# A change to a kernel

A Trainium2 kernel in raw Bass for eight cores. Each change is traced through the code before it is run; then its result is given, and at the end why.

## The inputs

From the reference program:

~~~python
kernel_name = 'mk_xattn_seq_d2_seqx_r8_94ce6d'
~~~

The reference program's inputs, by name, type and shape, before any split over the cores:

~~~text
x: float32 [4, 256, 256]
ctx_2048: float32 [4, 256, 256]
mask_BxS2_bf1: bool [4, 256]
L0_xattn_Wq: float32 [256, 256]
L0_xattn_Wk: float32 [256, 256]
L0_xattn_Wv: float32 [256, 256]
L0_xattn_Wo: float32 [256, 256]
L0_xattn_ln_gamma: float32 [256]
L0_xattn_ln_beta: float32 [256]
L0_xattn_gate: float32 [1]
L1_xattn_ln1_scale: float32 [256]
L1_xattn_ln1_offset: float32 [256]
L1_xattn_wq1: float32 [256, 2048]
L1_xattn_bq1: float32 [2048]
L1_xattn_wk1: float32 [256, 2048]
L1_xattn_bk1: float32 [2048]
L1_xattn_wv1: float32 [256, 2048]
L1_xattn_bv1: float32 [2048]
L1_xattn_wo1: float32 [2048, 256]
L1_xattn_bo1: float32 [256]
L1_xattn_bias_k1: float32 [1, 1, 16, 128]
L1_xattn_bias_v1: float32 [1, 1, 16, 128]
L1_xattn_ln2_scale: float32 [256]
L1_xattn_ln2_offset: float32 [256]
L1_xattn_wq2: float32 [256, 2048]
L1_xattn_bq2: float32 [2048]
L1_xattn_wk2: float32 [256, 2048]
L1_xattn_bk2: float32 [2048]
L1_xattn_wv2: float32 [256, 2048]
L1_xattn_bv2: float32 [2048]
L1_xattn_wo2: float32 [2048, 256]
L1_xattn_bo2: float32 [256]
L1_xattn_bias_k2: float32 [1, 1, 16, 128]
L1_xattn_bias_v2: float32 [1, 1, 16, 128]
L1_xattn_ln_mlp_scale: float32 [256]
L1_xattn_ln_mlp_offset: float32 [256]
L1_xattn_w_fc1: float32 [256, 1024]
L1_xattn_b_fc1: float32 [1024]
L1_xattn_w_fc2: float32 [1024, 256]
L1_xattn_b_fc2: float32 [256]
~~~

## The kernel

This version passes the check below. Parts that the changes do not touch are left out, as marked.

~~~python
from contextlib import ExitStack
import numpy as np
import concourse.bass as bass
from concourse import mybir
from concourse.alu_op_type import AluOpType as ALU
ACT = mybir.ActivationFunctionType
F32 = mybir.dt.float32
F32R = mybir.dt.float32r
U8 = mybir.dt.uint8
AX_X = mybir.AxisListType.X
P = 128
CORES = 8
BATCH, SEQ, HID = 4, 256, 256
QH = BATCH * SEQ // CORES // P
assert QH == 1
KT = HID // P
TT = SEQ // P
HEADS = 16
EPS = 1e-5
HD0 = HID // HEADS
SLOT0 = 32
HT0 = P // HD0
G0_PAIR = SLOT0 // HD0
HG0 = P // SLOT0
NG0 = HEADS // HG0
SCALE0 = float(HD0) ** -0.5
LAYERS = 2
HD = 128
SCALE = float(HD) ** -0.5
QUAD = 4
QW = QUAD * HD
QUADS = LAYERS * HEADS // QUAD
LQ = HEADS // QUAD
PAIRS = LAYERS * HEADS // 2
LP = HEADS // 2
TOK = SEQ + 1
KW = SEQ + 2
FF = 1024
FT = FF // P
WARM_UP = 10
VSLOTS = 4
PT_SLOTS = 4
WSLOTS = 2
W2_AT, W2_PARTS = 10, 4
C_LN = 0
NORMS = 4
C_GATE = C_LN + NORMS * 2 * KT
C_B1 = C_GATE + 1
C_OWN = C_B1 + FT
C_BQ = C_OWN + G0_PAIR
C_BK = C_BQ + LAYERS * HEADS
C_BIASK = C_BK + LAYERS * HEADS
C_BIASV = C_BIASK + LAYERS * HEADS
C_END = C_BIASV + LAYERS * HEADS
G0 = HEADS // 2
V, K, Q, A = "V", "K", "Q", "A"
GATED_FILL = {1: [(V, 0, 0)], 2: [(V, 0, 1)], 3: [(K, 0)], 4: [(K, 1)], 5: [(V, 1, 0)], 6: [(V, 1, 1)], 7: [(K, 2)],
              8: [(K, 3)], 9: [(V, 2, 0)]}
END_FILL = [
    {"transposes": [], "values": [(V, 2, 1)], "output": [(V, 3, 0), (V, 3, 1)], "norm": [(K, 4)], "queries": [(K, 5)]},
    {"transposes": [(K, 10)], "values": [(V, 5, 1)], "output": [(V, 6, 0), (K, 11)], "norm": [(K, 12)],
     "queries": [(K, 13)]},
]
STEP_FILL = {
    0: [(K, 6)], 1: [(K, 7)], 2: [(K, 8)], 3: [], 4: [(K, 9)], 5: [(V, 4, 0)], 6: [(V, 4, 1)], 7: [(V, 5, 0)],
    8: [(V, 6, 1)], 9: [], 10: [], 11: [], 12: [(K, 14)], 13: [(K, 15)], 14: [(V, 7, 0)], 15: [(V, 7, 1)],
}
B = "B"
GATED_AT = -(G0 + 3)
ACT_HI = {-12: [(V, 0, 0), (V, 0, 1)], -11: [(K, 0, 0)], -10: [(K, 0, 1)], -9: [(V, 1, 0)], -8: [(V, 1, 1)],
          -7: [(K, 1, 0), (K, 1, 1)], -6: [(V, 2, 0), (V, 2, 1)], -5: [(K, 2, 0), (K, 2, 1)],
          -4: [(V, 3, 0)], -3: [(V, 3, 1)], -1: [(K, 3, 0), (K, 3, 1)],
          0: [(K, 4, 0), (K, 4, 1)], 1: [(V, 4, 0)], 2: [(V, 4, 1)], 3: [(V, 5, 0), (V, 5, 1)],
          4: [(K, 5, 0), (K, 5, 1)], 5: [(K, 6, 0), (K, 6, 1)], 6: [(V, 6, 0), (V, 6, 1)],
          8: [(K, 7, 0)], 9: [(K, 7, 1)], 10: [(V, 7, 0)], 11: [(V, 7, 1)]}
POOL_LO = {-12: [(V, 0, 1), (B, 0)], -11: [(K, 0, 0)], -10: [(K, 0, 1)], -9: [(V, 1, 0)],
           -8: [(V, 1, 1), (B, 1)], -7: [(K, 1, 0), (K, 1, 1)], -6: [(V, 2, 0), (V, 2, 1)],
           -5: [(K, 2, 0), (K, 2, 1), (B, 2)], -4: [(V, 3, 0)], -3: [(V, 3, 1), (B, 3)], -1: [(K, 3, 0), (K, 3, 1)],
           0: [(K, 4, 0), (K, 4, 1)], 1: [(V, 4, 0), (B, 4)], 2: [(V, 4, 1)], 3: [(V, 5, 0), (V, 5, 1)],
           4: [(K, 5, 0), (K, 5, 1), (B, 5)], 5: [(K, 6, 0), (K, 6, 1)], 6: [(V, 6, 0), (V, 6, 1), (B, 6)],
           8: [(K, 7, 0)], 9: [(K, 7, 1)], 10: [(V, 7, 0)], 11: [(V, 7, 1), (B, 7)]}
def projection_order():
    order = ["Q0", "LN0", "K0"]
    for k in range(G0 + 2):
        order += GATED_FILL.get(k, [])
    for l in range(LAYERS):
        first, end = l * LP, END_FILL[l]
        order += end["transposes"] + end["values"] + end["output"] + end["norm"]
        order += [(Q, first)] + end["queries"] + [(Q, first + 1)]
        for p in range(first, first + LP):
            order += STEP_FILL[p]
            if p + 2 < first + LP:
                order.append((Q, p + 2))
    order += [(A, PAIRS - 1)] + [("F", i) for i in range(FT // 2)]
    return order
RING = projection_order()
RING_AT = {item: i for i, item in enumerate(RING)}
RING_BANKS = 3
def build_program(nc, x_rows, x_t, ctx_rows, ctx_t, mask_rows, cols, ident_in, w0q, w0k, w0v, w0o,
                  wv, wk, wq, wo, bv_rows, out_rows, w1, w2, out):
    with ExitStack() as ctx:
        def sb(name, shape, dt=F32, on=ctx):
            return on.enter_context(nc.sbuf_tensor(name, shape, dt))
        def sem(name):
            return ctx.enter_context(nc.semaphore(name))
        sc = ctx.enter_context(nc.psum_tensor("sc", [P, 2, 512], F32))
        pt_ps = ctx.enter_context(nc.psum_tensor("pt_ps", [P, 512], F32))
        a_ps = ctx.enter_context(nc.psum_tensor("a_ps", [P, 512], F32))
        o_ps = ctx.enter_context(nc.psum_tensor("o_ps", [P, 512], F32))
        ring = [ctx.enter_context(nc.psum_tensor(f"ring{i}", [P, 512], F32)) for i in range(RING_BANKS)]
        def ring_bank(item):
            return ring[RING_AT[item] % RING_BANKS]
        prm = sb("prm", [P, C_END])
        ident = sb("ident", [P, P])
        x = sb("x", [P, HID])
        xb = sb("xb", [P, HID])
        xn = sb("xn", [P, HID])
        zero, eps = sb("zero", [P, P]), sb("eps", [P, 1])
        hT = sb("hT", [P, KT, P])
        rows_b = sb("rows_b", [P, LAYERS + 1, HID])
        ln_st, ln_mv = sb("ln_st", [P, TT, 6]), sb("ln_mv", [P, TT, 2])
        ln_sd, ln_rstd = sb("ln_sd", [P, TT]), sb("ln_rstd", [P, TT])
        ct_raw = sb("ct_raw", [P, KT, SEQ])
        ctxH, ctxL = sb("ctxH", [P, KT, SEQ], F32R), sb("ctxL", [P, KT, SEQ], F32R)
        unread = sb("unread", [P, 2 * NORMS])
        nb, sm, rs = sb("nb", [P, 2, 2]), sb("sm", [P, 2, 2]), sb("rs", [P, 2, 2])
        pr = sb("pr", [P, 2, 2, KW])
        pt = sb("pt", [P, PT_SLOTS, 512])
        wv_raw, wk_raw, wq_raw = [sb(n, [P, 2, KT * QW]) for n in ("wv_raw", "wk_raw", "wq_raw")]
        wo_raw = sb("wo_raw", [P, QUAD * HID])
        wvH, wvL = sb("wvH", [P, WSLOTS, KT, QW], F32R), sb("wvL", [P, WSLOTS, KT, QW], F32R)
        wkH, wkL = sb("wkH", [P, WSLOTS, KT, QW], F32R), sb("wkL", [P, WSLOTS, KT, QW], F32R)
        woH, woL = sb("woH", [P, 2, QUAD, HID], F32R), sb("woL", [P, 2, QUAD, HID], F32R)
        bv_b = sb("bv_b", [P, 2, 2, QW])
        beta = sb("beta", [P, 2, QW])
        kb_d = sb("kb_d", [P, LAYERS * HEADS])
        kb_s = sb("kb_s", [P, LAYERS * HEADS])
        kbH, kbL = sb("kbH", [P, LAYERS * HEADS], F32R), sb("kbL", [P, LAYERS * HEADS], F32R)
        qH, qL = sb("qH", [P, 2, 2, P], F32R), sb("qL", [P, 2, 2, P], F32R)
        kH, kL = sb("kH", [P, VSLOTS, QUAD, KW], F32R), sb("kL", [P, VSLOTS, QUAD, KW], F32R)
        v = sb("v", [P, VSLOTS, TT, QW])
        a_last = sb("a_last", [P, 2, P])
        aH, aL = sb("aH", [P, 2, 2, P], F32R), sb("aL", [P, 2, 2, P], F32R)
        gated = ctx.enter_context(ExitStack())
        rows_in = gated.enter_context(ExitStack())
        c_rows, c_n = sb("c_rows", [P, TT, HID], F32, rows_in), sb("c_n", [P, TT, HID], F32, rows_in)
        rows_in.close()
        s0 = sb("s0", [P, 2, 2, SEQ], F32, gated)
        xt_raw = sb("xt_raw", [P, KT, P], F32, gated)
        anT = sb("anT", [P, KT, SEQ], F32, gated)
        w0q_s, w0k_s, w0v_s = [sb(n, [P, KT, HID], F32, gated) for n in ("w0q_s", "w0k_s", "w0v_s")]
        w0o_s = sb("w0o_s", [P, NG0, HID], F32, gated)
        q0mH, q0mL = [sb(n, [P, G0_PAIR, KT * P], F32R, gated) for n in ("q0mH", "q0mL")]
        k0H, k0L = [sb(n, [P, KT, SEQ], F32R, gated) for n in ("k0H", "k0L")]
        v0p = sb("v0p", [P, TT, HEADS, SLOT0], F32, gated)
        mask8, maskb = sb("mask8", [P, SEQ], U8, gated), sb("maskb", [P, SEQ], F32, gated)
        a0 = sb("a0", [P, NG0, P], F32, gated)
        gated.close()
        w1_s = sb("w1_s", [P, KT, FF])
        w2_s, w2H, w2L = sb("w2_s", [P, FT, HID]), sb("w2H", [P, FT, HID], F32R), sb("w2L", [P, FT, HID], F32R)
        gel = wq_raw[:, 0].rearrange("p (f q) -> p f q", q=P)
        gelH, gelL = [t[:, 0].rearrange("p k (f q) -> p (k f) q", q=P) for t in (wvH, wvL)]
        res = sb("res", [P, HID])
        d_crows = [sem(f"d_crows{t}") for t in range(TT)]
        d_xt, d_w0q, d_prm, d_ident, d_w0k, d_w0v, d_w0o = [
            sem("d_" + n) for n in ("xt", "w0q", "prm", "ident", "w0k", "w0v", "w0o")]
        d_ct, d_mask, d_x, d_rows, d_w1, d_w2, d_out = [
            sem("d_" + n) for n in ("ct", "mask", "x", "rows", "w1", "w2", "out")]
        d_wv, d_wk, d_wq, d_bv = [[sem(f"d_{n}{i}") for i in range(2)] for n in ("wv", "wk", "wq", "bv")]
        d_wo = [sem(f"d_wo{h}") for h in range(2)]
        c_hi, c_lo = sem("c_hi"), sem("c_lo")
        wv_hi, wv_lo, wk_hi, wk_lo = [
            [sem(f"{n}{i}") for i in range(WSLOTS)] for n in ("wv_hi", "wv_lo", "wk_hi", "wk_lo")]
        wo_hi, wo_lo = sem("wo_hi"), sem("wo_lo")
        beta_done, kb_diff, kb_scaled, kb_hi, kb_lo, kb_in = [
            sem(n) for n in ("beta_done", "kb_diff", "kb_scaled", "kb_hi", "kb_lo", "kb_in")]
        ln_stat, ln_agg, ln_dev, ln_rs, ln_xn, ln_tr, ln_aff = [
            sem(n) for n in ("ln_stat", "ln_agg", "ln_dev", "ln_rs", "ln_xn", "ln_tr", "ln_aff")]
        consts = sem("consts")
        q0_mm, q0m_hi, q0m_lo, k0_mm, k0_hi, k0_lo, v0_mm, v0_zero, v0_cp = [
            sem(n) for n in ("q0_mm", "q0m_hi", "q0m_lo", "k0_mm", "k0_hi", "k0_lo",
                             "v0_mm", "v0_zero", "v0_cp")]
        mask_s, mask_ready, gate_t, a0_cp, o0_mm = [
            sem(n) for n in ("mask_s", "mask_ready", "gate_t", "a0_cp", "o0_mm")]
        s_mm, s_max, s_exp, s_rs, s_norm, t_mm, pt_cp, pv_mm = [
            sem(n) for n in ("s_mm", "s_max", "s_exp", "s_rs", "s_norm", "t_mm", "pt_cp", "pv_mm")]
        a_hi, a_lo, o_mm, x_add, xb_add = [sem(n) for n in ("a_hi", "a_lo", "o_mm", "x_add", "xb_add")]
        q_mm, q_hi, q_lo, k_mm, k_hi, k_lo, v_mm, v_add = [
            sem(n) for n in ("q_mm", "q_hi", "q_lo", "k_mm", "k_hi", "k_lo", "v_mm", "v_add")]
        f1_mm, f1_gelu, w2_hi, w2_lo, gel_hi, gel_lo, f2_mm, f2_add = [
            sem(n) for n in ("f1_mm", "f1_gelu", "w2_hi", "w2_lo", "gel_hi", "gel_lo", "f2_mm", "f2_add")]
        as_f32 = lambda ap: ap.bitcast(F32)
        def w2_part(tile, i):
            f = FT // W2_PARTS
            return tile[:, i * f:(i + 1) * f, :]
        def context_bank(kt):
            return (ring_bank("LN0"), pt_ps)[kt]
        def gated_head(k, h):
            return k // 2 * HG0 + k % 2 + 2 * h
        def three_passes(pe, dst, lhs, rhs, first, last):
            pe.matmul(dst, lhs[0], rhs[0], start=first, stop=False)
            pe.matmul(dst, lhs[0], rhs[1], start=False, stop=False)
            return pe.matmul(dst, lhs[1], rhs[0], start=False, stop=last)
        def released(item):
            if item == "Q0":
                return q0m_lo, G0_PAIR
            if item == "LN0":
                return ln_aff, KT
            if item == "K0":
                return k0_lo, KT
            if item[0] == A:
                return a_hi, 2 * PAIRS
            if item[0] == "F":
                return f1_gelu, 2 * item[1] + 2
            if item[0] == V:
                return v_add, item[1] * TT + item[2] + 1
            return (k_lo, item[1] + 1) if item[0] == K else (q_lo, 2 * item[1] + 2)
        def split_count(n, halves):
            return n // WSLOTS * 2 + halves
        def heads_bank(p, h):
            hh = h if p == PAIRS - 1 else p % 2 * 2 + h
            return (ring_bank((A, p)) if p == PAIRS - 1 else a_ps)[:, hh * P:(hh + 1) * P]
        def half(ap, h):
            return ap[:, h * 512:(h + 1) * 512]
        def flat(ap):
            return ap.rearrange("p a b -> p (a b)")
        block = ctx.enter_context(nc.Block())
        @block.sync
        def _(sp):
            def load_wv(n):
                if n >= 2:
                    sp.wait_ge(wv_hi[(n - 2) % WSLOTS], split_count(n - 2, 2))
                    sp.wait_ge(wv_lo[(n - 2) % WSLOTS], split_count(n - 2, 2))
                sp.dma_start(wv_raw[:, n % 2, :], wv[n]).then_inc(d_wv[n % 2], 16)
            def load_wk(n):
                if n >= 2:
                    sp.wait_ge(wk_hi[(n - 2) % WSLOTS], split_count(n - 2, 2))
                    sp.wait_ge(wk_lo[(n - 2) % WSLOTS], split_count(n - 2, 2))
                sp.dma_start(wk_raw[:, n % 2, :], wk[n]).then_inc(d_wk[n % 2], 16)
            def load_bv(n):
                if n >= 2:
                    sp.wait_ge(beta_done, n - 1)
                src = bv_rows[n]
                sp.dma_start(flat(bv_b[:, n % 2]), bass.AP(tensor=src.tensor, offset=src.offset,
                                                           ap=[[0, P], [1, 2 * QW]])).then_inc(d_bv[n % 2], 16)
            def load_wq(n):
                if n >= 2:
                    sp.wait_ge(q_mm, 2 * (n - 2) + 2)
                sp.dma_start(wq_raw[:, n % 2, :], wq[n]).then_inc(d_wq[n % 2], 16)
            def load_wo(n, h):
                if n >= 1:
                    sp.wait_ge(wo_hi, 2 * n + h - 1)
                    sp.wait_ge(wo_lo, 2 * n + h - 1)
                sp.dma_start(half(wo_raw, h), half(wo[n], h)).then_inc(d_wo[h], 16)
            def load_w1():
                sp.wait_ge(x_add, 1)
                sp.dma_start(flat(w1_s[:, :, :]), w1).then_inc(d_w1, 16)
            def load_w2():
                sp.wait_ge(x_add, 1)
                sp.dma_start(flat(w2_s[:, :, :]), w2).then_inc(d_w2, 16)
            for t in range(TT):
                sp.dma_start(c_rows[:, t, :], ctx_rows[:, t * HID:(t + 1) * HID]).then_inc(d_crows[t], 16)
            sp.dma_start(ident[:, :], ident_in).then_inc(d_ident, 16)
            sp.dma_start(prm[:, :], cols).then_inc(d_prm, 16)
            sp.dma_start(flat(xt_raw[:, :, :]), x_t).then_inc(d_xt, 16)
            sp.dma_start(flat(w0q_s[:, :, :]), w0q).then_inc(d_w0q, 16)
            sp.dma_start(flat(w0k_s[:, :, :]), w0k).then_inc(d_w0k, 16)
            sp.dma_start(mask8[:, :], mask_rows).then_inc(d_mask, 16)
            sp.dma_start(flat(w0v_s[:, :, :]), w0v).then_inc(d_w0v, 16)
            sp.dma_start(flat(ct_raw[:, :, :]), ctx_t).then_inc(d_ct, 16)
            load_wv(0)
            load_wk(0)
            load_bv(0)
            load_wv(1)
            load_bv(1)
            load_wk(1)
            sp.dma_start(flat(w0o_s[:, :, :]), w0o).then_inc(d_w0o, 16)
            sp.dma_start(x[:, :], x_rows).then_inc(d_x, 16)
            sp.dma_start(flat(rows_b[:, :, :]), bass.AP(tensor=out_rows.tensor, offset=out_rows.offset,
                                                        ap=[[0, P], [1, (LAYERS + 1) * HID]])).then_inc(d_rows, 16)
            done_at = {item[:2]: step for step in sorted(POOL_LO) for item in POOL_LO[step]}
            later = [(2 * (n - 1) + h, load_wo, n, h) for n in range(1, QUADS) for h in range(2)]
            for n in range(2, QUADS):
                later += [(done_at[V, n - 2], load_wv, n), (done_at[B, n - 2], load_bv, n),
                          (done_at[K, n - 2], load_wk, n), (2 * (n - 2) - 1, load_wq, n)]
            later += [(-8, load_wq, 0), (-6, load_wq, 1), (-5, load_wo, 0, 0), (-5, load_wo, 0, 1)]
            later += [(5, load_w2), (7, load_w1)]
            for step, load, *quad in sorted(later, key=lambda entry: entry[0]):
                load(*quad)
            sp.wait_ge(f2_add, 1)
            sp.dma_start(out, res[:, :]).then_inc(d_out, 16)
            sp.wait_ge(d_out, 16)
        @block.tensor
        def _(pe):
            def take_bank(item):
                i = RING_AT[item]
                if i >= RING_BANKS:
                    pe.wait_ge(*released(RING[i - RING_BANKS]))
                return ring_bank(item)
            def norm_transposes(i):
                pe.wait_ge(ln_xn, TT + i)
                for kt in range(KT):
                    mm = pe.transpose(pt_ps[:, kt * P:(kt + 1) * P], xn[:, kt * P:(kt + 1) * P], ident[:, :])
                mm.then_inc(ln_tr, 1)
            def project_v(n, tt):
                dst = take_bank((V, n, tt))
                pe.wait_ge(wv_lo[n % WSLOTS], split_count(n, 2))
                for kt in range(KT):
                    t = slice(tt * P, (tt + 1) * P)
                    w = n % WSLOTS
                    mm = three_passes(pe, dst[:, :], (ctxH[:, kt, t], ctxL[:, kt, t]),
                                      (wvH[:, w, kt, :], wvL[:, w, kt, :]), kt == 0, kt == KT - 1)
                mm.then_inc(v_mm, 1)
            def project_k(p):
                dst = take_bank((K, p))
                n = p // 2
                pe.wait_ge(wk_lo[n % WSLOTS], split_count(n, 2))
                for h in range(2):
                    for kt in range(KT):
                        c = (p % 2 * 2 + h) * HD
                        mm = three_passes(pe, dst[:, h * SEQ:(h + 1) * SEQ],
                                          (wkH[:, n % WSLOTS, kt, c:c + HD], wkL[:, n % WSLOTS, kt, c:c + HD]),
                                          (ctxH[:, kt, :], ctxL[:, kt, :]), kt == 0, kt == KT - 1)
                mm.then_inc(k_mm, 1)
            def project_q(p):
                dst = take_bank((Q, p))
                n = p // 2
                pe.wait_ge(d_wq[n % 2], 16 * (n // 2 + 1))
                pe.wait_ge(ln_aff, KT * (p // LP + 2))
                for h in range(2):
                    for kt in range(KT):
                        c = kt * QW + (p % 2 * 2 + h) * HD
                        mm = pe.matmul(dst[:, h * P:(h + 1) * P], wq_raw[:, n % 2, c:c + HD], hT[:, kt, :],
                                       start=kt == 0, stop=kt == KT - 1)
                mm.then_inc(q_mm, 1)
            def fill(items):
                for item in items:
                    if item[0] == V:
                        project_v(*item[1:])
                    else:
                        project_k(*item[1:])
            def keep_warm(products):
                for _ in range(products):
                    pe.matmul(sc[:, 0, 0:P], zero[:, :], zero[:, :], start=True, stop=True)
# ... lines 345 to 360 left out
            def gated_keys(t):
                if t == 0:
                    pe.wait_ge(d_w0k, 16)
                    pe.wait_ge(ln_aff, KT)
                else:
                    pe.wait_ge(k0_lo, t)
                for kt in range(KT):
                    mm = pe.matmul(ring_bank("K0")[:, t * SEQ:(t + 1) * SEQ], w0k_s[:, kt, t * P:(t + 1) * P],
                                   anT[:, kt, :], start=kt == 0, stop=kt == KT - 1)
                mm.then_inc(k0_mm, 1)
            def gated_rows():
                dst = a_ps
                pe.wait_ge(d_w0v, 16)
                for tt in range(TT):
                    for kt in range(KT):
                        mm = pe.matmul(dst[:, tt * HID:(tt + 1) * HID], anT[:, kt, tt * P:(tt + 1) * P],
                                       w0v_s[:, kt, :], start=kt == 0, stop=kt == KT - 1)
                mm.then_inc(v0_mm, 1)
            def transposes(s):
                pe.wait_ge(s_norm, s + 1)
                if s >= 1:
                    pe.wait_ge(pt_cp, s)
                for h in range(2):
                    for tt in range(TT):
                        c = (h * TT + tt) * P
                        mm = pe.transpose(pt_ps[:, c:c + P], pr[:, s % 2, h, tt * P:(tt + 1) * P], ident[:, :])
                mm.then_inc(t_mm, 1)
            def gated_scores(k):
# ... lines 389 to 395 left out
                for i, (q0, k0) in enumerate(passes):
                    for h in range(2):
                        r = gated_head(k, h) % HT0 // G0_PAIR * SLOT0
                        mm = pe.matmul(sc[:, h, 0:SEQ], q0[r:r + SLOT0, k % G0_PAIR, t * P:(t + 1) * P],
                                       k0[r:r + SLOT0, t, :], start=i == 0, stop=i == len(passes) - 1)
                mm.then_inc(s_mm, 1)
# ... lines 402 to 415 left out
            def gated_output(g):
                if g == 0:
                    pe.wait_ge(d_w0o, 16)
                pe.wait_ge(a0_cp, g + 1)
                mm = pe.matmul(o_ps[:, 0:HID], a0[:, g, :], w0o_s[:, g, :], start=g == 0, stop=g == NG0 - 1)
                if g == NG0 - 1:
                    mm.then_inc(o0_mm, 1)
# ... lines 423 to 440 left out
            def scores(p):
# ... lines 442 to 449 left out
                for h in range(2):
                    hh = p % 2 * 2 + h
                    mm = three_passes(pe, sc[:, h, 0:KW], (qH[:, p % 2, h, :], qL[:, p % 2, h, :]),
                                      (kH[:, n % VSLOTS, hh, :], kL[:, n % VSLOTS, hh, :]), True, True)
                mm.then_inc(s_mm, 1)
# ... lines 455 to 548 left out
            pe.wait_ge(xb_add, LAYERS + 1)
            for f in range(FT):
                pe.wait_ge(gel_lo, f // 2 + 1)
                mm = three_passes(pe, o_ps[:, 0:HID], (gelH[:, f, :], gelL[:, f, :]), (w2H[:, f, :], w2L[:, f, :]),
                                  f == 0, f == FT - 1)
            mm.then_inc(f2_mm, 1)
        @block.scalar
        def _(act):
            def norm_affine(i, kt, dst, src):
                act.wait_ge(ln_tr, i + 1)
                c = C_LN + i * 2 * KT + kt
                act.activation(dst, src, ACT.Identity, bias=prm[:, c + KT:c + KT + 1],
                               scale=prm[:, c:c + 1]).then_inc(ln_aff, 1)
            def gated_keys_hi(t):
                act.wait_ge(k0_mm, t + 1)
                act.activation(k0H[:, t, :], ring_bank("K0")[:, t * SEQ:(t + 1) * SEQ], ACT.Copy).then_inc(k0_hi, 1)
            def load_table(func, i):
                act.activation(unread[:, i:i + 1], eps[:, :], func)
            def norm_deviation(i):
                tiles = TT if i == 0 else 1
                act.wait_ge(ln_agg, TT + i)
                act.activation(ln_sd[:, 0:tiles], ln_mv[:, 0:tiles, 1], ACT.Sqrt,
                               bias=eps[:, :]).then_inc(ln_dev, 1)
            def splits_hi(step):
                for kind, n, h in ACT_HI.get(step, []):
                    raw, hi, loaded, done, used = {
                        V: (wv_raw, wvH, d_wv, wv_hi, v_mm), K: (wk_raw, wkH, d_wk, wk_hi, k_mm)}[kind]
                    act.wait_ge(loaded[n % 2], 16 * (n // 2 + 1))
                    if n >= WSLOTS:
                        act.wait_ge(used, 2 * (n - WSLOTS) + 2)
                    act.activation(half(flat(hi[:, n % WSLOTS]), h), half(raw[:, n % 2, :], h),
                                   ACT.Copy).then_inc(done[n % WSLOTS], 1)
            def exponentials(s, src, scale, width):
                act.wait_ge(s_max, s + 1)
                if s >= 2:
                    act.wait_ge(t_mm, s - 1)
                    act.wait_ge(s_rs, s - 1)
                for h in range(2):
                    e = act.activation(pr[:, s % 2, h, 0:width], src[:, h, 0:width], ACT.Exp,
                                       bias=nb[:, s % 2, h:h + 1], scale=scale, accum_out=sm[:, s % 2, h:h + 1])
                e.then_inc(s_exp, 1)
            def copy_transposed(s):
                act.wait_ge(t_mm, s + 1)
                if s >= PT_SLOTS:
                    act.wait_ge(pv_mm, s - PT_SLOTS + 1)
                act.activation(pt[:, s % PT_SLOTS, :], pt_ps[:, :], ACT.Copy).then_inc(pt_cp, 1)
            def key_hi(p):
                act.wait_ge(k_mm, p + 1)
                n = p // 2
                if n >= VSLOTS:
                    act.wait_ge(s_mm, G0 + 2 * (n - VSLOTS) + 2)
                act.activation(kH[:, n % VSLOTS, p % 2 * 2:p % 2 * 2 + 2, 0:SEQ],
                               ring_bank((K, p))[:, :].rearrange("p (h t) -> p h t", h=2),
                               ACT.Copy, scale=SCALE).then_inc(k_hi, 1)
            def query_hi(p):
                act.wait_ge(q_mm, p + 1)
                if p >= 2:
                    act.wait_ge(s_mm, G0 + p - 1)
                for h in range(2):
                    c = C_BQ + 2 * p + h
                    act.activation(qH[:, p % 2, h, :], ring_bank((Q, p))[:, h * P:(h + 1) * P], ACT.Identity,
                                   bias=prm[:, c:c + 1]).then_inc(q_hi, 1)
            def values_hi(p):
                act.wait_ge(pv_mm, G0 + p + 1)
                if p >= 2:
                    act.wait_ge(o_mm, p - 1)
                for h in range(2):
                    c = C_BIASV + 2 * p + h
                    dst = aH[:, p % 2, h, :] if p < PAIRS - 1 else a_last[:, h, :]
                    act.activation(dst, heads_bank(p, h), ACT.Identity, bias=prm[:, c:c + 1]).then_inc(a_hi, 1)
            def fill_hi(items):
                for item in items:
                    if item[0] == K:
                        key_hi(item[1])
            act.wait_ge(consts, 2)
            load_table(ACT.Sqrt, 0)
            norm_deviation(0)
            load_table(ACT.Exp, 1)
            act.wait_ge(d_prm, 16)
            act.activation(prm[:, C_GATE:C_GATE + 1], prm[:, C_GATE:C_GATE + 1], ACT.Tanh).then_inc(gate_t, 1)
            act.wait_ge(kb_scaled, 1)
            act.activation(kbH[:, :], kb_s[:, :], ACT.Copy).then_inc(kb_hi, 1)
            norm_affine(0, 0, anT[:, 0, :], context_bank(0)[:, 0:SEQ])
            act.wait_ge(d_ct, 16)
            for kt in range(KT):
                act.activation(ctxH[:, kt, :], ct_raw[:, kt, :], ACT.Copy).then_inc(c_hi, 1)
            gated_keys_hi(0)
            splits_hi(GATED_AT - 1)
            for k in range(G0 + 3):
                if k >= 4 and k % 2 == 0:
                    g = (k - 4) // 2
                    act.wait_ge(pv_mm, k - 2)
                    act.activation(a0[:, g, :], a_ps[:, g * P:(g + 1) * P], ACT.Copy).then_inc(a0_cp, 1)
                if 2 <= k < G0 + 2:
                    copy_transposed(k - 2)
                if k == 1:
                    gated_keys_hi(1)
                fill_hi(GATED_FILL.get(k - 1, []))
                splits_hi(GATED_AT + k)
                if k < G0:
                    exponentials(k, s0[:, k % 2], -1.0, SEQ)
            for l in range(LAYERS):
                first, last = l * LP, (l + 1) * LP - 1
                load_table(ACT.Sqrt, 2 * l + 2)
                norm_deviation(l + 1)
                load_table(ACT.Exp, 2 * l + 3)
                fill_hi(END_FILL[l]["output"])
                for kt in range(KT):
                    norm_affine(l + 1, kt, hT[:, kt, :], pt_ps[:, kt * P:(kt + 1) * P])
                fill_hi(END_FILL[l]["norm"])
                query_hi(first)
                fill_hi(END_FILL[l]["queries"])
                query_hi(first + 1)
                for p in range(first, min(last + 2, PAIRS - 2)):
                    if p > first:
                        copy_transposed(G0 + p - 1)
                    if p <= last:
                        exponentials(G0 + p, sc, 1.0, TOK)
                    fill_hi(STEP_FILL[p] if p <= last else END_FILL[l + 1]["transposes"])
                    if p + 2 <= last:
                        query_hi(p + 2)
                    if first < p:
                        values_hi(p - 1)
                    if p <= last:
                        splits_hi(p)
                    if p == last + 1:
                        fill_hi(END_FILL[l + 1]["values"])
            p = PAIRS - 1
            copy_transposed(G0 + p - 2)
            exponentials(G0 + p - 1, sc, 1.0, TOK)
            values_hi(p - 2)
            copy_transposed(G0 + p - 1)
            exponentials(G0 + p, sc, 1.0, TOK)
            copy_transposed(G0 + p)
            values_hi(p - 1)
            values_hi(p)
            load_table(ACT.Sqrt, 2 * NORMS - 2)
            norm_deviation(NORMS - 1)
            load_table(ACT.Gelu, 2 * NORMS - 1)
            for f in range(FT):
                act.wait_ge(f1_mm, f // 2 + 1)
                act.activation(gel[:, f, :], ring_bank(("F", f // 2))[:, f % 2 * P:(f % 2 + 1) * P], ACT.Gelu,
                               bias=prm[:, C_B1 + f:C_B1 + f + 1]).then_inc(f1_gelu, 1)
        @block.vector
        def _(dve):
            def norm(i, srcs, dsts, done):
                for t, src in enumerate(srcs):
                    if i == 0:
                        dve.wait_ge(d_crows[t], 16)
                    dve.bn_stats(ln_st[:, t, :], src).then_inc(ln_stat, 1)
                dve.wait_ge(ln_stat, done + len(srcs))
                for t in range(len(srcs)):
                    dve.bn_aggr(ln_mv[:, t, :], ln_st[:, t, :]).then_inc(ln_agg, 1)
                t = len(srcs)
                dve.wait_ge(ln_dev, i + 1)
                dve.reciprocal(ln_rstd[:, 0:t], ln_sd[:, 0:t]).then_inc(ln_rs, 1)
                dve.wait_ge(ln_rs, i + 1)
                for t, (src, dst) in enumerate(zip(srcs, dsts)):
                    dve.tensor_scalar(dst, src, ln_mv[:, t, 0:1], ln_rstd[:, t:t + 1],
                                      ALU.subtract, ALU.mult).then_inc(ln_xn, 1)
            def maxima(p):
                s = G0 + p
                dve.wait_ge(s_mm, s + 1)
                dve.wait_ge(s_exp, s - 1)
                dve.tensor_reduce(nb[:, s % 2, :], sc[:, :, 0:TOK], AX_X, ALU.max, negate=True).then_inc(s_max, 1)
            def normalise(s):
                dve.wait_ge(s_exp, s + 1)
                dve.reciprocal(rs[:, s % 2, :], sm[:, s % 2, :]).then_inc(s_rs, 1)
                dve.wait_ge(s_rs, s + 1)
                for h in range(2):
                    t = dve.tensor_scalar(pr[:, s % 2, h, 0:SEQ], pr[:, s % 2, h, 0:SEQ],
                                          rs[:, s % 2, h:h + 1], None, ALU.mult)
                t.then_inc(s_norm, 1)
            def value_add(n, tt):
                dve.wait_ge(v_mm, TT * n + tt + 1)
                dve.wait_ge(beta_done, n + 1)
                if n >= VSLOTS:
                    dve.wait_ge(pv_mm, G0 + 2 * (n - VSLOTS) + 2)
                dve.tensor_tensor(v[:, n % VSLOTS, tt, :], ring_bank((V, n, tt))[:, :], beta[:, n % 2, :],
                                  ALU.add).then_inc(v_add, 1)
            def key_lo(p):
                n = p // 2
                dve.wait_ge(k_hi, p + 1)
                hh = p % 2 * 2
                dve.scalar_tensor_tensor(kL[:, n % VSLOTS, hh:hh + 2, 0:SEQ],
                                         ring_bank((K, p))[:, :].rearrange("p (h t) -> p h t", h=2), SCALE,
                                         as_f32(kH[:, n % VSLOTS, hh:hh + 2, 0:SEQ]),
                                         ALU.mult, ALU.subtract).then_inc(k_lo, 1)
            def query_lo(p):
                dve.wait_ge(q_hi, 2 * p + 2)
                for h in range(2):
                    c = C_BQ + 2 * p + h
                    dve.scalar_tensor_tensor(qL[:, p % 2, h, :], ring_bank((Q, p))[:, h * P:(h + 1) * P],
                                             prm[:, c:c + 1], as_f32(qH[:, p % 2, h, :]),
                                             ALU.add, ALU.subtract).then_inc(q_lo, 1)
            def values_lo(p):
                dve.wait_ge(a_hi, 2 * p + 2)
                for h in range(2):
                    c, hh = C_BIASV + 2 * p + h, p % 2 * 2 + h
                    dve.scalar_tensor_tensor(aL[:, p % 2, h, :], a_ps[:, hh * P:(hh + 1) * P], prm[:, c:c + 1],
                                             as_f32(aH[:, p % 2, h, :]), ALU.add, ALU.subtract).then_inc(a_lo, 1)
            def split_wo_hi(n, h):
                dve.wait_ge(d_wo[h], 16 * (n + 1))
                if n >= 2:
                    dve.wait_ge(o_mm, 2 * (n - 2) + 2)
                dve.tensor_copy(half(flat(woH[:, n % 2]), h), half(wo_raw[:, :], h)).then_inc(wo_hi, 1)
            def fill_lo(items):
                for item in items:
                    if item[0] == V:
                        value_add(*item[1:])
                    else:
                        key_lo(item[1])
            def mask_queries():
                src = ring_bank("Q0")[:, 0:KT * P]
                for i in range(G0_PAIR):
                    dve.tensor_scalar(q0mH[:, i, :], src, prm[:, C_OWN + i:C_OWN + i + 1], None,
                                      ALU.mult).then_inc(q0m_hi, 1)
                for i in range(G0_PAIR):
                    dve.wait_ge(q0m_hi, i + 1)
                    dve.scalar_tensor_tensor(q0mL[:, i, :], src, prm[:, C_OWN + i:C_OWN + i + 1],
                                             as_f32(q0mH[:, i, :]), ALU.mult, ALU.subtract).then_inc(q0m_lo, 1)
            def gated_keys_lo(t):
                dve.wait_ge(k0_hi, t + 1)
                dve.tensor_tensor(k0L[:, t, :], ring_bank("K0")[:, t * SEQ:(t + 1) * SEQ], as_f32(k0H[:, t, :]),
                                  ALU.subtract).then_inc(k0_lo, 1)
            def gated_values_copy():
                dve.wait_ge(v0_zero, 1)
                dve.wait_ge(v0_mm, 1)
                dve.tensor_copy(v0p[:, :, :, 0:HD0].rearrange("p t h d -> p (t h) d"),
                                a_ps[:, :].rearrange("p (n d) -> p n d", d=HD0)).then_inc(v0_cp, 1)
            def gated_maxima(k):
                dve.wait_ge(s_mm, k + 1)
                if k >= 2:
                    dve.wait_ge(s_exp, k - 1)
                for h in range(2):
                    t = dve.tensor_tensor_reduce(
                        out=s0[:, k % 2, h, :], in0=sc[:, h, 0:SEQ], in1=maskb[:, :],
                        scale=-1.0, scalar=3.0e38, op0=ALU.add, op1=ALU.min, accum_out=nb[:, k % 2, h:h + 1])
                t.then_inc(s_max, 1)
            dve.memset(zero[:, :], 0.0).then_inc(consts, 1)
            dve.memset(eps[:, :], EPS).then_inc(consts, 1)
            norm(0, [c_rows[:, t, :] for t in range(TT)], [c_n[:, t, :] for t in range(TT)], 0)
            dve.wait_ge(d_prm, 16)
            dve.wait_ge(ln_tr, 1)
            dve.tensor_scalar(anT[:, 1, :], context_bank(1)[:, 0:SEQ], prm[:, C_LN + 1:C_LN + 2],
                              prm[:, C_LN + KT + 1:C_LN + KT + 2], ALU.mult, ALU.add).then_inc(ln_aff, 1)
            dve.wait_ge(q0_mm, 1)
            mask_queries()
            gated_keys_lo(0)
            dve.wait_ge(d_mask, 16)
            dve.tensor_copy(maskb[:, :], mask8[:, :]).then_inc(mask_s, 1)
            dve.wait_ge(mask_s, 1)
            dve.tensor_scalar(maskb[:, :], maskb[:, :], 1.0, 3.0e38, ALU.subtract, ALU.mult).then_inc(mask_s, 1)
            dve.wait_ge(mask_s, 2)
            dve.tensor_scalar(maskb[:, :], maskb[:, :], 10.0, None, ALU.mult).then_inc(mask_ready, 1)
            dve.wait_ge(mask_ready, 1)
            gated_maxima(0)
            dve.wait_ge(wv_hi[0], 1)
            dve.tensor_tensor(half(flat(wvL[:, 0]), 0), half(wv_raw[:, 0, :], 0), as_f32(half(flat(wvH[:, 0]), 0)),
                              ALU.subtract).then_inc(wv_lo[0], 1)
            gated_values_copy()
            for k in range(G0):
                if k >= 1:
                    gated_maxima(k)
                fill_lo(GATED_FILL.get(k - 1, []))
                if k == 1:
                    gated_keys_lo(1)
                normalise(k)
            for k in range(G0 - 1, G0 + 2):
                fill_lo(GATED_FILL.get(k, []))
            fill_lo(END_FILL[0]["values"])
            dve.wait_ge(d_x, 16)
            dve.wait_ge(d_rows, 16)
            dve.wait_ge(gate_t, 1)
            for l in range(LAYERS):
                first, last = l * LP, (l + 1) * LP - 1
                if l == 0:
                    dve.wait_ge(o0_mm, 1)
                    dve.scalar_tensor_tensor(x[:, :], o_ps[:, 0:HID], prm[:, C_GATE:C_GATE + 1], x[:, :],
                                             ALU.mult, ALU.add).then_inc(x_add, 1)
                else:
                    dve.wait_ge(o_mm, l * LP)
                    dve.wait_ge(xb_add, l)
                    dve.tensor_tensor(x[:, :], o_ps[:, 0:HID], xb[:, :], ALU.add).then_inc(x_add, 1)
                dve.wait_ge(x_add, l + 1)
                norm(l + 1, [x[:, :]], [xn[:, :]], TT + l)
                fill_lo(END_FILL[l]["output"] + END_FILL[l]["norm"])
                query_lo(first)
                fill_lo(END_FILL[l]["queries"])
                for p in range(first, min(last + 2, PAIRS - 2)):
                    if first + 2 <= p < last:
                        values_lo(p - 2)
                    if p <= last:
                        maxima(p)
                    if p < last:
                        query_lo(p + 1)
                    if last <= p <= last + 1:
                        values_lo(p - 2)
                    if p <= last:
                        split_wo_hi(p // 2, p % 2)
                        normalise(G0 + p)
                    fill_lo(STEP_FILL[p] if p <= last else END_FILL[l + 1]["transposes"])
                    if W2_AT <= p < W2_AT + W2_PARTS:
                        i = p - W2_AT
                        dve.wait_ge(d_w2, 16)
                        dve.tensor_copy(w2_part(w2H, i), w2_part(w2_s, i)).then_inc(w2_hi, 1)
                    if p == last + 1:
                        values_lo(p - 1)
                        fill_lo(END_FILL[l + 1]["values"])
            p = PAIRS - 1
            maxima(p - 1)
            values_lo(p - 3)
            query_lo(p)
            split_wo_hi((p - 1) // 2, (p - 1) % 2)
            normalise(G0 + p - 1)
            maxima(p)
            fill_lo(STEP_FILL[p - 1])
            values_lo(p - 2)
            normalise(G0 + p)
            fill_lo(STEP_FILL[p])
            values_lo(p - 1)
            dve.wait_ge(o_mm, LAYERS * LP)
            norm(NORMS - 1, [o_ps[:, 0:HID]], [xn[:, :]], TT + LAYERS)
            dve.wait_ge(ln_tr, NORMS)
            c = C_LN + (NORMS - 1) * 2 * KT
            for kt in range(KT):
                dve.tensor_scalar(hT[:, kt, :], pt_ps[:, kt * P:(kt + 1) * P],
                                  prm[:, c + kt:c + kt + 1], prm[:, c + KT + kt:c + KT + kt + 1],
                                  ALU.mult, ALU.add).then_inc(ln_aff, 1)
            dve.tensor_tensor(xb[:, :], o_ps[:, 0:HID], rows_b[:, LAYERS, :], ALU.add).then_inc(xb_add, 1)
            for i in range(FT // 2):
                f = slice(2 * i, 2 * i + 2)
                dve.wait_ge(f1_gelu, 2 * i + 2)
                dve.tensor_copy(gelH[:, f, :], gel[:, f, :]).then_inc(gel_hi, 1)
                dve.wait_ge(gel_hi, i + 1)
                dve.tensor_tensor(gelL[:, f, :], gel[:, f, :], as_f32(gelH[:, f, :]), ALU.subtract).then_inc(gel_lo, 1)
            dve.wait_ge(xb_add, LAYERS + 1)
            dve.wait_ge(f2_mm, 1)
            dve.tensor_tensor(res[:, :], o_ps[:, 0:HID], xb[:, :], ALU.add).then_inc(f2_add, 1)
        @block.gpsimd
        def _(pool):
            def value_bias(n):
                pool.wait_ge(d_bv[n % 2], 16 * (n // 2 + 1))
                if n >= 2:
                    pool.wait_ge(v_add, TT * (n - 2) + TT)
                pool.tensor_tensor(beta[:, n % 2, :], bv_b[:, n % 2, 0, :], bv_b[:, n % 2, 1, :],
                                   ALU.subtract).then_inc(beta_done, 1)
            def key_bias(n):
                if n >= VSLOTS:
                    pool.wait_ge(s_mm, G0 + 2 * (n - VSLOTS) + 2)
                for dst, src in ((kH, kbH), (kL, kbL)):
                    t = pool.tensor_scalar(dst[:, n % VSLOTS, :, SEQ:KW],
                                           as_f32(src[:, n * QUAD:(n + 1) * QUAD]).unsqueeze(2).to_broadcast(
                                               [P, QUAD, KW - SEQ]), 1.0, 1.0, ALU.mult, ALU.mult)
                t.then_inc(kb_in, 1)
            def splits_lo(step):
                for kind, n, *h in POOL_LO.get(step, []):
                    if kind == B:
                        value_bias(n)
                        continue
                    h, = h
                    raw, hi, lo, ready, done = {
                        V: (wv_raw, wvH, wvL, wv_hi, wv_lo), K: (wk_raw, wkH, wkL, wk_hi, wk_lo)}[kind]
                    pool.wait_ge(ready[n % WSLOTS], split_count(n, h + 1))
                    pool.tensor_tensor(half(flat(lo[:, n % WSLOTS]), h), half(raw[:, n % 2, :], h),
                                       as_f32(half(flat(hi[:, n % WSLOTS]), h)),
                                       ALU.subtract).then_inc(done[n % WSLOTS], 1)
            def split_wo_lo(n, h):
                pool.wait_ge(wo_hi, 2 * n + h + 1)
                if n >= 2:
                    pool.wait_ge(o_mm, 2 * (n - 2) + 2)
                pool.tensor_tensor(half(flat(woL[:, n % 2]), h), half(wo_raw[:, :], h),
                                   as_f32(half(flat(woH[:, n % 2]), h)), ALU.subtract).then_inc(wo_lo, 1)
# ... lines 922 to 925 left out
            pool.wait_ge(kb_diff, 1)
            pool.tensor_scalar(kb_s[:, :], kb_d[:, :], SCALE, 1.0, ALU.mult, ALU.mult).then_inc(kb_scaled, 1)
            pool.wait_ge(kb_hi, 1)
            pool.tensor_tensor(kbL[:, :], kb_s[:, :], as_f32(kbH[:, :]), ALU.subtract).then_inc(kb_lo, 1)
# ... lines 930 to 939 left out
            for l in range(LAYERS):
                for p in range(l * LP, (l + 1) * LP):
                    if p < PAIRS - 1:
                        split_wo_lo(p // 2, p % 2)
                    if p % LP == 0:
                        pool.wait_ge(x_add, l + 1)
                        pool.tensor_tensor(xb[:, :], x[:, :], rows_b[:, l, :], ALU.add).then_inc(xb_add, 1)
                    splits_lo(p)
                    if W2_AT <= p < W2_AT + W2_PARTS:
# ... lines 949 to 954 left out
def _by_partition(a):
    n = a.shape[0] // P
    return a.reshape(n, P, a.shape[1]).transpose(1, 0, 2).reshape(P, -1)
def _layout(i):
# ... lines 959 to 966 left out
    cols.append(f[pre + "b_fc1"].reshape(FT, P).T)
    own = np.arange(P)[:, None] // HD0 % G0_PAIR == np.arange(G0_PAIR)[None, :]
    cols.append(np.where(own, np.float32(SCALE0), np.float32(0)))
    for name in ("bq", "bk", "bias_k", "bias_v"):
# ... lines 971 to 975 left out
    def quads(name):
        w = np.stack(layer(name)).reshape(LAYERS, KT, P, LQ, QW)
        return w.transpose(0, 3, 2, 1, 4).reshape(QUADS, P, KT * QW)
# ... lines 979 to 990 left out
    for c in range(CORES):
# ... lines 992 to 994 left out
        maps.append({"x_rows": rows, "x_t": _by_partition(rows.T), "ctx_rows": _by_partition(f["ctx_2048"][b]),
                     "ctx_t": _by_partition(f["ctx_2048"][b].T), "mask_rows": np.broadcast_to(mask, (P, SEQ)),
                     **shared})
    return [{k: np.ascontiguousarray(v) for k, v in m.items()} for m in maps]
def kernel(**inputs):
    import concourse.bacc as bacc
    from concourse.bass_utils import run_bass_kernel_spmd
    nc = bacc.Bacc("TRN2", target_bir_lowering=False, num_devices=CORES)
    maps = _layout(inputs)
    args = {name: nc.dram_tensor(name, a.shape, mybir.dt.from_np(a.dtype), kind="ExternalInput").ap()
            for name, a in maps[0].items()}
    out = nc.dram_tensor("out", (P, HID), F32, kind="ExternalOutput").ap()
    build_program(nc, **args, out=out)
    r = run_bass_kernel_spmd(nc, maps, core_ids=list(range(CORES)))
    return np.stack([r.results[c]["out"] for c in range(CORES)]).reshape(BATCH, SEQ, HID)
~~~

## The check

Each version is built for the chip and then run in the instruction-level simulator with its race detector on. The run must end, and the outputs must be finite and agree with the reference within bounds. A version can fail by a data race, a semaphore race, a deadlock, NaN or inf, wrong values, a read of memory that it has not written, or a refusal by the build. The simulator fills memory that was never written with NaN and refuses most reads of bytes that still belong to an earlier tile. The race detector takes semaphore waits and drains, with what follows from them, as order. Queue order serves between TensorE's matmuls and transposes, except in the row-tile case below; on another engine it does not order a compute instruction's write after an earlier compute instruction's read, whatever the distance. It also counts as data races, when nothing orders them, two engines on one PSUM bank and 32-partition quadrant, reads included; two matmuls from different row tiles of one tiling mode into one bank and quadrant; and two Pool instructions in which different Q7 cores both read or both write the same 16 partitions, the cores being counted from each operand's start partition. A wait on an engine's compute instruction covers its earlier compute instructions. Most reads of SBUF or PSUM bytes last written under another tensor's name are refused, padding included.

## Change 1, to the kernel above

~~~diff
--- before.py
+++ after.py
@@ -716,7 +716,7 @@
                 dve.reciprocal(rs[:, s % 2, :], sm[:, s % 2, :]).then_inc(s_rs, 1)
                 dve.wait_ge(s_rs, s + 1)
                 for h in range(2):
-                    t = dve.tensor_scalar(pr[:, s % 2, h, 0:SEQ], pr[:, s % 2, h, 0:SEQ],
+                    t = dve.tensor_scalar(pr[:, s % 2, h, 0:KW].rearrange("p (a b) -> p a b", a=3), pr[:, s % 2, h, 0:KW].rearrange("p (a b) -> p a b", a=2),
                                           rs[:, s % 2, h:h + 1], None, ALU.mult)
                 t.then_inc(s_norm, 1)
             def value_add(n, tt):
~~~

### Trace

1. The diff has one hunk, in `normalise(s)`. The `tensor_scalar` output goes from `pr[:, s % 2, h, 0:SEQ]` to `0:KW` viewed with `a=3`. The input goes from `0:SEQ` to `0:KW` viewed with `a=2`. The scalar `rs[:, s % 2, h:h + 1]`, the operation, `s_norm`, the trip counts and all waits stay as they were. The only buffer touched is `pr`, in SBUF.

2. Shapes. `KW = SEQ + 2 = 258`. The output is [128, 3, 86] with steps 86 and 1, and the input is [128, 2, 129] with steps 129 and 1. Both divide evenly, 3 x 86 = 2 x 129 = 258. Both stay inside one row of `pr`, declared `[P, 2, 2, KW]`, so nothing runs into the next head or slot. Partitions still come from dim 0.

3. Does the different split move values? Each side walks columns 0 to 257 once in ascending order, so flat element i of the input meets flat element i of the output. Read as a stream, columns 0 to 255 receive the same products as before. Whether the builder demands equal dims, 3 x 86 against 2 x 129, the Trainium skill does not say. That stays a risk for the build and is not decided by a printed line.

4. Could a two-port mode disturb the in-place update? The Trainium skill's VectorE page, on performance modes, asks for outermost non-unit dims that are both even, or odd and equal. Here both views cover the same columns 0 to 257 in the same order. The data is fp32, so 2x_1P does not engage. Each address is read before its own result is written.

5. Who writes the two added columns, 256 and 257? Besides `normalise` itself, the writer of `pr` in the printed code is `exponentials`: `act.activation(pr[:, s % 2, h, 0:width], ...)`. The gated loop calls it as `exponentials(k, s0[:, k % 2], -1.0, SEQ)`, so width is 256 and columns 0 to 255 are written. The layer loop calls it with `TOK`, so width is 257 and columns 0 to 256 are written. No printed call of `exponentials` writes column 257.

6. First trip, s = 0. `dve.wait_ge(s_exp, 1)` passes after both heads of slot 0 have columns 0 to 255. `reciprocal` raises `s_rs` to 1 and the wait on it passes. Head 0's `tensor_scalar` then reads columns 0 to 257 of `pr[:, 0, 0]`. Columns 256 and 257 have had no write, so those 8 bytes per partition are the NaN fill. The old read stopped at 255.

7. Could another printed line have filled them? The printed memsets cover `zero` and `eps` only. `pr` is allocated through `sb` on the outer stack, and no alias of it is printed; the aliases in view are `gel`, `gelH` and `gelL`, on other tensors. Some Pool lines before the `kb_diff` wait and after `kbL` are left out, and the printed lines show no fill of `pr` in them. DVE has no wait for such a fill before `normalise(0)` either: it waits on `s_exp` and `s_rs`.

8. Trip s = 1 uses slot 1 with the same gap. A middle trip, s = 4, reuses slot 0, whose columns 256 and 257 hold only the product of unwritten bytes made at s = 0. In the layers, s = 8 is the first with 257 columns. Column 256 is then real, while column 257 still has no source. The last trip, s = 23, is the same.

9. Does the bad value reach an output? `transposes` reads `tt * P:(tt + 1) * P` with tt = 0 and 1, so columns 0 to 255. `accum_out` in `exponentials` sums columns just produced. No printed reader uses column 257, so the output may stay finite. The fault lies in the read itself.

10. Does the wider write race? `exponentials(s)` for s >= 2 waits `t_mm` to s - 1. `transposes(s - 2)` had itself waited `s_norm` to s - 1, the increment on head 1's `tensor_scalar`, which covers head 0's. The next overwrite of `pr` by ScalarE, column 256 included, is therefore ordered after the normalise. Before the read, `s_exp` orders ScalarE's writes. Semaphore counts are unchanged, so no deadlock arises.

11. Weighing. The certain fault on every schedule is the read of columns 256 and 257 of `pr` at `normalise(0)`, before any write to them. The mismatched dims could bring a build refusal earlier, but no line or skill page establishes it. The NaN product is a consequence of the same read. The forecast is a refusal for reading memory never written.

Verdict before the run: it reads memory that it has not written, or goes out of bounds (chance of passing: 5 in 100).

### Result

The version read memory that it had not written, or went out of bounds.

~~~text
RuntimeError: Attempt to read data for sbuf tensor pr (id: 26) accessed memory that's partially uninitialized
~~~

## Trying a fix

Step 6 found it: the message's `pr` is the input of `normalise(0)`, partially uninitialized at columns 256 and 257; id 26 is only its handle. Both slots need a source for these columns, which one DVE `memset` before the norms gives while keeping the change's `0:KW` views.

~~~diff
--- before.py
+++ after.py
@@ -786,4 +786,5 @@
                         scale=-1.0, scalar=3.0e38, op0=ALU.add, op1=ALU.min, accum_out=nb[:, k % 2, h:h + 1])
                 t.then_inc(s_max, 1)
+            dve.memset(pr[:, :, :, SEQ:KW], 0.0)
             dve.memset(zero[:, :], 0.0).then_inc(consts, 1)
             dve.memset(eps[:, :], EPS).then_inc(consts, 1)
~~~

Both heads of both slots now have columns 256 and 257 written. The memset precedes `s_max` on DVE; ScalarE waits for `s_max`, and `normalise(0)` waits for `s_exp`, so the read and ScalarE's later writes of column 256 are ordered. No count or space changes. What remains is a refusal of 3 x 86 against 2 x 129, which the read fault could have hidden, but the build had already let it through. Chance of passing: 83 in 100.

The patched version passed the check.

The run confirms that the zeroed columns end the refusal and that the simulator accepts 3 x 86 against 2 x 129 in place; the patched version was not run on a chip. The patch only quiets the check: no printed reader takes the two columns, so the results used are the same as without it. It gives up no part of the change and adds one DVE instruction. No other printed place needs mending.

## Why change 1 failed

Most reads of memory never written are refused even where the result goes unused; the stated check lists such a read among the failures. Before the change, the `0:SEQ` operands kept `normalise` within the 256 columns that the narrowest `exponentials` call writes.

By the printed code only the checker objects to this read: the product is elementwise, so leftover bytes in 256 and 257 reach no printed consumer. Whether a chip gives right results with the 3 x 86 output against the 2 x 129 input was not run.

The trace in hindsight. The forecast was right. Steps 5 and 6 decided it. One sentence of step 7 is false: DVE did have order after an early Pool fill. ScalarE waits `kb_scaled` before `exponentials(0)`, so the `s_exp` wait in `normalise(0)` covers Pool's instructions ahead of the `kb_scaled` one. The forecast does not rest on that sentence. Step 8 is inexact about s = 4: `normalise(2)` had already multiplied columns 256 and 257 of slot 0 again, so they do not hold only the product made at s = 0. They still have no written source. Step 3's doubt about unequal dims is settled for the build and the simulator, since the patched version keeps them and passes. Step 7 rested partly on left-out Pool lines; the message confirms that they did not fill all of `pr` before the read. Step 9's finite output with the unwritten bytes in place was not run: the read stopped the failing version, and the patched version holds zeros there at the first read.

To carry over. When a change widens what an instruction reads, compare the new range with all that has been written before the first read, here `SEQ` columns against `KW`, even if later readers never use the added part.
